# A change to a kernel

A Trainium2 kernel in raw Bass. Each change is traced through the code before it is run; then its result is given, and at the end why.

## The inputs

From the reference program:

~~~python
kernel_name = 'mk_dlrm_tower_d1_rec_r8_9862b5'
~~~

The reference program's inputs, by name, type and shape:

~~~text
dense_ctx: float32 [2048, 16]
ids: int32 [2048, 27]
tbl_0: float32 [125000, 128]
tbl_1: float32 [12500, 128]
tbl_2: float32 [12500, 128]
tbl_3: float32 [1250, 128]
tbl_4: float32 [1000, 128]
tbl_5: float32 [1000, 128]
tbl_6: float32 [12500, 128]
tbl_7: float32 [1000, 128]
tbl_8: float32 [12500, 128]
tbl_9: float32 [12500, 128]
tbl_10: float32 [1250, 128]
tbl_11: float32 [1000, 128]
tbl_12: float32 [1250, 128]
tbl_13: float32 [1000, 128]
tbl_14: float32 [1250, 128]
tbl_15: float32 [12500, 128]
tbl_16: float32 [1000, 128]
tbl_17: float32 [12500, 128]
tbl_18: float32 [1000, 128]
tbl_19: float32 [1250, 128]
tbl_20: float32 [1250, 128]
tbl_21: float32 [1000, 128]
tbl_22: float32 [1000, 128]
tbl_23: float32 [1000, 128]
tbl_24: float32 [1250, 128]
tbl_25: float32 [1000, 128]
tbl_26: float32 [1000, 128]
W_top1: float32 [367, 512]
b_top1: float32 [512]
W_top2: float32 [512, 256]
b_top2: float32 [256]
W_top3: float32 [256, 1]
~~~

## The kernel

This version passes the check below. Lines that stand in the diff are not repeated here, as marked.

~~~python
import concourse.bass as bass
from concourse import mybir
# ... lines 3 to 13 stand in the diff
LANE = CHUNK // GROUP
HALVES = CHUNK // P
COLS = GROUP * FEATURES
PAIRS = 2
PAIR_USED = GROUP // PAIRS * FEATURES
PAIR_COLS = 64
DIST = (FEATURES - 1) // 2
N_TILE = FEATURES // 3
PAIR_ROWS = N_TILE * DIST
# ... lines 23 to 48 stand in the diff
        def sbuf(name, shape, dt=fp32):
            return ctx.enter_context(nc.sbuf_tensor(name, shape, dt))
        def psum(name):
# ... lines 52 to 65 stand in the diff
        b1_sb = sbuf("b1_sb", [P, o1_tiles])
# ... lines 67 to 118 stand in the diff
                k0 += K_ROWS[k]
            sp.dma_start(w2_sb[:, :, :], w2.rearrange("(k p) o -> p k o", p=P)).then_inc(weights_in, 16)
# ... lines 121 to 239 stand in the diff
                pe.wait_ge(h1_ready, c + 1)
                for o in range(o2_tiles):
                    for k in range(o1_tiles):
                        last = nc.tensor.matmul(h2_ps[:, o * CHUNK:(o + 1) * CHUNK],
                                                w2_sb[:, k, o * P:(o + 1) * P], h1[:, k, :],
                                                start=(k == 0), stop=(k == o1_tiles - 1))
                last.then_inc(l2_full, 1)
# ... lines 247 to 279 stand in the diff
                last.then_inc(h1_ready, 1)
            def relu2(c):
                act.wait_ge(l2_full, c + 1)
                for o in range(o2_tiles):
# ... lines 284 to 346 stand in the diff
    return order
def kernel(**inputs):
    import numpy as np
    import concourse.bacc as bacc
    from concourse.bass_utils import run_bass_kernel_spmd
    def columns(v):
        return np.ascontiguousarray(np.asarray(v).reshape(-1, P).T)
    nc = bacc.Bacc("TRN2", target_bir_lowering=False, num_devices=1)
# ... lines 355 to 360 stand in the diff
        "b2": columns(inputs["b_top2"]),
        "w3": columns(inputs["W_top3"]),
    }
    for f in range(FEATURES):
        arrays[f"tbl_{f}"] = np.asarray(inputs[f"tbl_{f}"])
# ... lines 366 to 372 stand in the diff
~~~

## The check

Each version is built for the chip and then run in the instruction-level simulator with its race detector on. The run must end, and the outputs must be finite and agree with the reference within bounds. A version can fail by a data race, a semaphore race, a deadlock, NaN or inf, wrong values, a read of memory that it has not written, or a refusal by the build. The simulator fills memory that was never written with NaN and refuses most reads of bytes that still belong to an earlier tile.

## Change 1, to the kernel above

~~~diff
--- before.py
+++ after.py
@@ -3,11 +3,20 @@
 from contextlib import ExitStack
 BATCH = 2048
 FEATURES = 27
+TABLE_ROWS = [125000, 12500, 12500, 1250, 1000, 1000, 12500, 1000, 12500, 12500, 1250, 1000, 1250, 1000, 1250, 12500,
+              1000, 12500, 1000, 1250, 1250, 1000, 1000, 1000, 1250, 1000, 1000]
 DIM = 128
 DENSE = 16
 HIDDEN1 = 512
 HIDDEN2 = 256
 P = 128
+N_LOOKUP = 9
+LOOKUP_ROWS = min(TABLE_ROWS)
+LOOKUP = [f for f in range(FEATURES) if TABLE_ROWS[f] == LOOKUP_ROWS][:N_LOOKUP]
+GATHER = [f for f in range(FEATURES) if f not in LOOKUP]
+PART_ROWS = 8
+LOOKUP_PARTS = LOOKUP_ROWS // PART_ROWS
+ORDER = GATHER + LOOKUP
 CHUNK = 256
 N_CHUNKS = BATCH // CHUNK
 GROUP = 4
@@ -23,26 +32,38 @@
 DENSE_ROWS = (P - PAIR_ROWS, DENSE - (P - PAIR_ROWS), 0)
 K_ROWS = tuple(PAIR_ROWS + d for d in DENSE_ROWS)
 F_PER_SLOT = 4
-SLOT_FEATURES = [list(range(f, min(f + F_PER_SLOT, FEATURES))) for f in range(0, FEATURES, F_PER_SLOT)]
-SLOTS = [(h, g) for h in range(HALVES) for g in range(len(SLOT_FEATURES))]
-N_FILLS = len(SLOTS)
+SLOTS = [list(range(f, min(f + F_PER_SLOT, len(GATHER)))) for f in range(0, len(GATHER), F_PER_SLOT)]
+N_GATHERS = HALVES * len(SLOTS)
 T_PER_BANK = 4
 N_GRAMS = LANE // T_PER_BANK
-MIRROR = DIST
-X_ROWS = FEATURES + MIRROR
-def step_order(with_fill, with_mlp):
-    order, fills = [], 0
+X_ROWS = FEATURES + DIST
+UNIT_ROWS = 4
+UNITS_PER_TABLE = PART_ROWS // UNIT_ROWS
+N_UNITS = N_LOOKUP * UNITS_PER_TABLE
+UNIT_RING = 3
+LOOKUP_BANKS = 3
+STAGES = 4
+def step_order(with_gather, with_lookup):
+    order = []
+    gathers = iter(range(N_GATHERS))
+    def gather():
+        k = next(gathers, None)
+        if with_gather and k is not None:
+            order.append(("gather", k))
     for b in range(N_GRAMS):
         order.append(("gram", b))
-        if with_fill:
-            while fills * N_GRAMS < N_FILLS * (b + 1):
-                order.append(("fill", fills))
-                fills += 1
-        if with_mlp and b in (7, 10, 13):
-            order.append((("layer1", "layer2", "layer3")[(b - 7) // 3], 0))
+        if b % 5 == 4:
+            gather()
+    mlp = {3: "layer1", 5: "layer2", 7: "layer3"}
+    for k in range(N_LOOKUP):
+        if with_lookup:
+            order.append(("lookup", k))
+        if k in mlp:
+            order.append((mlp[k], 0))
+        gather()
     return order
-def dlrm_tower(nc, dense_t, ids, tables, w1, b1, w2, b2, w3, y_out):
-    fp32, i32 = mybir.dt.float32, mybir.dt.int32
+def dlrm_tower(nc, dense_t, ids, lookup_ids, tables, w1, b1, w2, b2, w3, y_out):
+    fp32, fp32r, i32 = mybir.dt.float32, mybir.dt.float32r, mybir.dt.int32
     ALU, ACT = mybir.AluOpType, mybir.ActivationFunctionType
     o1_tiles, o2_tiles = HIDDEN1 // P, HIDDEN2 // P
     with ExitStack() as ctx:
@@ -52,14 +73,19 @@
             return ctx.enter_context(nc.psum_tensor(name, [P, 512], fp32))
         def semaphore(name):
             return ctx.enter_context(nc.semaphore(name))
-        x_dram = [nc.dram_tensor(f"gram_dram{p}", [X_ROWS, FEATURES, GROUP, LANE], fp32, kind="Internal").ap()
-                  for p in range(2)]
+        x_dram = nc.dram_tensor("gram_dram", [X_ROWS, FEATURES, GROUP, LANE], fp32, kind="Internal").ap()
         identity = sbuf("identity", [P, P])
         index = [sbuf(f"index{p}", [P, HALVES, FEATURES], i32) for p in range(2)]
-        rows = [sbuf(f"rows{k}", [P, len(SLOT_FEATURES[g]) * DIM]) for k, (h, g) in enumerate(SLOTS)]
+        rows = [sbuf(f"rows{g}", [P, len(SLOTS[g]) * DIM]) for g in range(len(SLOTS))]
+        table_hi = sbuf("table_hi", [LOOKUP_PARTS, N_LOOKUP, PART_ROWS, DIM], fp32r)
+        table_lo = sbuf("table_lo", [LOOKUP_PARTS, N_LOOKUP, PART_ROWS, DIM], fp32r)
+        row_number_int = sbuf("row_number_int", [P, PART_ROWS], i32)
+        row_number = sbuf("row_number", [P, PART_ROWS])
+        ids_all = sbuf("ids_all", [P, N_LOOKUP, CHUNK], i32)
+        one_hot = [sbuf(f"one_hot{i}", [LOOKUP_PARTS, UNIT_ROWS, CHUNK], fp32r) for i in range(UNIT_RING)]
         emb = [sbuf(f"emb{p}", [P, LANE, PAIRS, PAIR_COLS]) for p in range(2)]
-        gram = [sbuf(f"gram{p}", [P, 2 * FEATURES, LANE]) for p in range(2)]
-        z = [sbuf(f"z{p}", [P, 3, CHUNK]) for p in range(2)]
+        gram = sbuf("gram", [P, PAIR_USED, LANE])
+        z = sbuf("z", [P, 3, CHUNK])
         w1_sb = sbuf("w1_sb", [P, 3, HIDDEN1])
         w2_sb = sbuf("w2_sb", [P, o1_tiles, HIDDEN2])
         w3_sb = sbuf("w3_sb", [P, o2_tiles])
@@ -67,52 +93,86 @@
         b2_sb = sbuf("b2_sb", [P, o2_tiles])
         h1 = sbuf("h1", [P, o1_tiles, CHUNK])
         h2 = sbuf("h2", [P, o2_tiles, CHUNK])
-        y_sb = [sbuf(f"y_sb{p}", [1, CHUNK]) for p in range(2)]
-        fill_ps = [psum(f"fill_ps{i}") for i in range(2)]
+        y_sb = sbuf("y_sb", [1, CHUNK])
+        gather_ps = psum("gather_ps")
+        lookup_bank = [psum(f"lookup_ps{i}") for i in range(2)]
+        lookup_ps = [lookup_bank[i % 2][:, i // 2 * CHUNK:(i // 2 + 1) * CHUNK] for i in range(LOOKUP_BANKS)]
         gram_ps = [psum(f"gram_ps{i}") for i in range(2)]
         h1_ps = [psum(f"h1_ps{i}") for i in range(2)]
         h2_ps = psum("h2_ps")
-        y_ps = psum("y_ps")
+        y_ps = h1_ps[0][0:1, 0:CHUNK]
         weights_in = semaphore("weights_in")
         ident_zero = semaphore("ident_zero")
-        ident_ready = semaphore("ident_ready")
+        consts_ready = semaphore("consts_ready")
+        row_number_ready = semaphore("row_number_ready")
+        stage_in = [semaphore(f"stage_in{i}") for i in range(STAGES)]
+        table_hi_ready = semaphore("table_hi_ready")
+        table_lo_ready = semaphore("table_lo_ready")
         pad_ready = semaphore("pad_ready")
         index_ready = [semaphore(f"index_ready{p}") for p in range(2)]
-        rows_in = [semaphore(f"rows_in{k}") for k in range(len(SLOTS))]
-        fill_full = semaphore("fill_full")
-        fill_out = semaphore("fill_out")
+        rows_in = [semaphore(f"rows_in{g}") for g in range(len(SLOTS))]
+        transposed = semaphore("transposed")
+        gather_out = semaphore("gather_out")
+        ids_ready = semaphore("ids_ready")
+        unit_ready = semaphore("unit_ready")
+        unit_free = semaphore("unit_free")
+        lookup_out = semaphore("lookup_out")
         gram_full = semaphore("gram_full")
         gram_out_act = semaphore("gram_out_act")
         gram_out_dve = semaphore("gram_out_dve")
-        x_written = [semaphore(f"x_written{p}") for p in range(2)]
-        z_ready = [semaphore(f"z_ready{p}") for p in range(2)]
+        x_written = semaphore("x_written")
+        z_ready = semaphore("z_ready")
         l1_full = semaphore("l1_full")
         h1_ready = semaphore("h1_ready")
         l2_full = semaphore("l2_full")
         h2_ready = semaphore("h2_ready")
         l3_full = semaphore("l3_full")
         y_ready = semaphore("y_ready")
-        y_stored = [semaphore(f"y_stored{p}") for p in range(2)]
+        y_stored = semaphore("y_stored")
         sp_passed = semaphore("sp_passed")
         pool_passed = semaphore("pool_passed")
+        ROWS_FREE = len(SLOTS)
+        GATHER_FREE = 1
+        LOOKUP_FREE = LOOKUP_BANKS
+        GRAM_FREE = 2
+        DMA_FREE = 16
         N_WEIGHTS = 7
-        X_WRITES = 2 * GROUP
-        Z_READS = 3 + 2
-        def gram_block(p, q, b):
-            return gram[p][64 * q:64 * q + 2 * FEATURES, :, b * T_PER_BANK:(b + 1) * T_PER_BANK]
-        def gram_block_ps(q, b):
-            src = gram_ps[b % 2][64 * q:64 * q + 2 * FEATURES, 0:T_PER_BANK * COLS]
-            return src.rearrange("m (t c) -> m c t", c=COLS)[:, q * 2 * FEATURES:(q + 1) * 2 * FEATURES, :]
+        X_WRITES = 16 * 2 * GROUP
+        Z_READS = 16 * 5
         def settle(engine):
             engine.sem_inc(sp_passed if engine is nc.sync else pool_passed, 1)
+        def gram_block(q, b):
+            return gram[64 * q:64 * q + PAIR_USED, :, b * T_PER_BANK:(b + 1) * T_PER_BANK]
+        def gram_block_ps(q, b):
+            src = gram_ps[b % 2][64 * q:64 * q + PAIR_USED, 0:T_PER_BANK * COLS]
+            return src.rearrange("m (t c) -> m c t", c=COLS)[:, q * PAIR_USED:(q + 1) * PAIR_USED, :]
+        def stage(i):
+            flat = emb[1][:, :, :, :].rearrange("p t q c -> p (t q c)")
+            return flat[0:LOOKUP_PARTS, i * PART_ROWS * DIM:(i + 1) * PART_ROWS * DIM]
         block = ctx.enter_context(nc.Block())
         @block.sync
         def _(sp):
+            sp.sem_inc(x_written, DMA_FREE)
+            sp.sem_inc(z_ready, DMA_FREE)
+            sp.sem_inc(y_stored, DMA_FREE)
             def load_index(c, p):
                 src = ids[bass.ds(c * CHUNK, CHUNK), :].rearrange("(h p) f -> p h f", p=P)
                 sp.dma_start(index[p][:, :, :], src).then_inc(index_ready[p], 16)
+            def load_ids(c):
+                src = lookup_ids[:, bass.ds(c * CHUNK, CHUNK)]
+                sp.dma_start(ids_all[:, :, :], src.partition_broadcast(P)).then_inc(ids_ready, 16)
+            def load_table(k):
+                src = tables[LOOKUP[k]].rearrange("(p r) d -> p (r d)", r=PART_ROWS)
+                sp.dma_start(stage(k % STAGES), src).then_inc(stage_in[k % STAGES], 16)
             load_index(0, 0)
+            load_ids(0)
+            for k in range(STAGES):
+                load_table(k)
             load_index(1, 1)
+            for k in range(STAGES, N_LOOKUP):
+                sp.wait_ge(table_hi_ready, k - STAGES + 1)
+                sp.wait_ge(table_lo_ready, k - STAGES + 1)
+                load_table(k)
             k0 = 0
             for k in range(3):
                 sp.dma_start(w1_sb[0:K_ROWS[k], k, :], w1[k0:k0 + K_ROWS[k], :]).then_inc(weights_in, 16)
@@ -121,119 +181,116 @@
             sp.dma_start(w3_sb[:, :], w3).then_inc(weights_in, 16)
             sp.dma_start(b1_sb[:, :], b1).then_inc(weights_in, 16)
             sp.dma_start(b2_sb[:, :], b2).then_inc(weights_in, 16)
-            def step(c, p, use, reload, reuse):
-                if reload:
-                    sp.wait_ge(fill_full, (c + 1) * N_FILLS)
+            sp.wait_ge(unit_ready, N_UNITS)
+            load_ids(1)
+            def step(c, p, prefetch):
+                if prefetch:
+                    sp.wait_ge(unit_ready, (c + 2) * N_UNITS)
+                    settle(sp)
+                    load_ids(c + 2)
+                    sp.wait_ge(transposed, (c + 1) * N_GATHERS + ROWS_FREE)
                     settle(sp)
                     load_index(c + 2, p)
-                sp.wait_ge(gram_out_act, (c + 1) * N_GRAMS)
-                sp.wait_ge(gram_out_dve, (c + 1) * N_GRAMS)
-                if reuse:
-                    sp.wait_ge(z_ready[p], use * 16 * Z_READS)
+                sp.wait_ge(gram_out_act, (c + 1) * N_GRAMS + GRAM_FREE)
+                sp.wait_ge(gram_out_dve, (c + 1) * N_GRAMS + GRAM_FREE)
+                settle(sp)
+                sp.wait_ge(z_ready, c * Z_READS + DMA_FREE)
                 settle(sp)
                 for s in range(GROUP):
                     r = 64 * (s // 2) + FEATURES * (s % 2)
                     cols = slice(FEATURES * (s % 2), FEATURES * (s % 2 + 1))
-                    sp.dma_start(x_dram[p][0:FEATURES, :, s, :], gram[p][r:r + FEATURES, cols, :]
-                                 ).then_inc(x_written[p], 16)
-                    sp.dma_start(x_dram[p][FEATURES:X_ROWS, :, s, :], gram[p][r:r + MIRROR, cols, :]
-                                 ).then_inc(x_written[p], 16)
-                sp.wait_ge(x_written[p], (use + 1) * 16 * X_WRITES)
-                settle(sp)
-                if reuse:
-                    sp.wait_ge(l1_full, c - 1)
+                    sp.dma_start(x_dram[0:FEATURES, :, s, :], gram[r:r + FEATURES, cols, :]
+                                 ).then_inc(x_written, 16)
+                    sp.dma_start(x_dram[FEATURES:X_ROWS, :, s, :], gram[r:r + DIST, cols, :]
+                                 ).then_inc(x_written, 16)
+                sp.wait_ge(l1_full, c + 1)
+                sp.wait_ge(x_written, (c + 1) * X_WRITES + DMA_FREE)
                 settle(sp)
                 row = FEATURES * CHUNK
                 for k in range(3):
                     n0 = k * N_TILE
-                    src = bass.AP(x_dram[p].tensor, (n0 + 1) * row + n0 * CHUNK,
+                    src = bass.AP(x_dram.tensor, (n0 + 1) * row + n0 * CHUNK,
                                   [[row + CHUNK, N_TILE], [row, DIST], [1, CHUNK]])
-                    sp.dma_start(z[p][0:PAIR_ROWS, k, :], src).then_inc(z_ready[p], 16)
-                sp.dma_start(z[p][PAIR_ROWS:K_ROWS[0], 0, :],
-                             dense_t[0:DENSE_ROWS[0], bass.ds(c * CHUNK, CHUNK)]).then_inc(z_ready[p], 16)
-                sp.dma_start(z[p][PAIR_ROWS:K_ROWS[1], 1, :],
-                             dense_t[DENSE_ROWS[0]:DENSE, bass.ds(c * CHUNK, CHUNK)]).then_inc(z_ready[p], 16)
-            def store(c, p):
-                sp.wait_ge(y_ready, c + 1)
+                    sp.dma_start(z[0:PAIR_ROWS, k, :], src).then_inc(z_ready, 16)
+                sp.dma_start(z[PAIR_ROWS:K_ROWS[0], 0, :],
+                             dense_t[0:DENSE_ROWS[0], bass.ds(c * CHUNK, CHUNK)]).then_inc(z_ready, 16)
+                sp.dma_start(z[PAIR_ROWS:K_ROWS[1], 1, :],
+                             dense_t[DENSE_ROWS[0]:DENSE, bass.ds(c * CHUNK, CHUNK)]).then_inc(z_ready, 16)
+                sp.wait_ge(y_ready, c + 2)
                 settle(sp)
                 sp.dma_start(y_out[bass.ds(c * CHUNK, CHUNK), :].rearrange("b o -> o b"),
-                             y_sb[p][:, :]).then_inc(y_stored[p], 16)
-            step(0, 0, 0, True, False)
-            step(1, 1, 0, True, False)
-            store(0, 0)
-            with sp.Fori(0, N_CHUNKS // 2 - 2) as i:
-                step(i * 2 + 2, 0, i + 1, True, True)
-                store(i * 2 + 1, 1)
-                step(i * 2 + 3, 1, i + 1, True, True)
-                store(i * 2 + 2, 0)
-            last = N_CHUNKS - 2
-            step(last, 0, last // 2, False, True)
-            store(last - 1, 1)
-            step(last + 1, 1, last // 2, False, True)
-            store(last, 0)
-            store(last + 1, 1)
-            for p in range(2):
-                sp.wait_ge(y_stored[p], 16 * N_CHUNKS // 2)
+                             y_sb[:, :]).then_inc(y_stored, 16)
+            with sp.Fori(0, N_CHUNKS // 2 - 1) as i:
+                step(i * 2, 0, True)
+                step(i * 2 + 1, 1, True)
+            step(N_CHUNKS - 2, 0, False)
+            step(N_CHUNKS - 1, 1, False)
+            sp.wait_ge(y_stored, 16 * N_CHUNKS + DMA_FREE)
         @block.gpsimd
         def _(pool):
+            def gathers(c, p, use):
+                pool.wait_ge(index_ready[p], (use + 1) * 16)
+                settle(pool)
+                for k in range(N_GATHERS):
+                    h, g = divmod(k, len(SLOTS))
+                    pool.wait_ge(transposed, c * N_GATHERS + k + 1)
+                    settle(pool)
+                    for j, n in enumerate(SLOTS[g]):
+                        f = ORDER[n]
+                        pool.indirect_dma_start(
+                            rows[g][:, j * DIM:(j + 1) * DIM], None, tables[f],
+                            bass.IndirectOffsetOnAxis(index[p][:, h, f:f + 1], 0)).then_inc(rows_in[g], 16)
+            nc.gpsimd.iota(row_number_int[:, :], [[1, PART_ROWS]], base=0, channel_multiplier=PART_ROWS
+                           ).then_inc(consts_ready, 1)
             nc.gpsimd.memset(identity[:, :], 0.0).then_inc(ident_zero, 1)
             pool.wait_ge(ident_zero, 1)
             nc.gpsimd.affine_select(out=identity[:, :], in_=identity[:, :], compare_op=ALU.not_equal, fill=1.0,
-                                    base=0, pattern=[[-1, P]], channel_multiplier=1).then_inc(ident_ready, 1)
-            def gathers(c, p, use, reuse):
-                pool.wait_ge(index_ready[p], (use + 1) * 16)
-                for k, (h, g) in enumerate(SLOTS):
-                    if reuse:
-                        pool.wait_ge(fill_full, (c - 1) * N_FILLS + k + 1)
-                        settle(pool)
-                    for j, f in enumerate(SLOT_FEATURES[g]):
-                        pool.indirect_dma_start(
-                            rows[k][:, j * DIM:(j + 1) * DIM], None, tables[f],
-                            bass.IndirectOffsetOnAxis(index[p][:, h, f:f + 1], 0)).then_inc(rows_in[k], 16)
-            gathers(0, 0, 0, False)
-            gathers(1, 1, 0, True)
-            with pool.Fori(0, N_CHUNKS // 2 - 1) as i:
-                gathers(i * 2 + 2, 0, i + 1, True)
-                gathers(i * 2 + 3, 1, i + 1, True)
+                                    base=0, pattern=[[-1, P]], channel_multiplier=1).then_inc(consts_ready, 1)
+            with pool.Fori(0, N_CHUNKS // 2) as i:
+                gathers(i * 2, 0, i)
+                gathers(i * 2 + 1, 1, i)
         @block.tensor
         def _(pe):
-            pe.wait_ge(ident_ready, 1)
-            def fill(c, k, lead):
-                h, g = SLOTS[k]
-                pe.wait_ge(rows_in[k], (c + 1) * 16 * len(SLOT_FEATURES[g]))
-                if not lead or k >= 2:
-                    pe.wait_ge(fill_out, c * N_FILLS + k - 1)
-                for j in range(len(SLOT_FEATURES[g])):
-                    last = nc.tensor.transpose(fill_ps[k % 2][:, j * P:(j + 1) * P],
-                                               rows[k][:, j * DIM:(j + 1) * DIM], identity[:, :])
-                last.then_inc(fill_full, 1)
-            def step(c, p, use, with_fill, with_mlp, lead):
-                pe.wait_ge(fill_out, (c + 1) * N_FILLS)
-                for what, b in step_order(with_fill, with_mlp):
-                    if what == "gram":
-                        if not lead or b >= 2:
-                            pe.wait_ge(gram_out_act, c * N_GRAMS + b - 1)
-                            pe.wait_ge(gram_out_dve, c * N_GRAMS + b - 1)
-                        for t in range(T_PER_BANK):
-                            group = emb[p][:, b * T_PER_BANK + t, :, :]
-                            last = nc.tensor.matmul(gram_ps[b % 2][:, t * COLS:(t + 1) * COLS],
-                                                    group.rearrange("d q c -> d (q c)"), group[:, :, 0:PAIR_USED],
-                                                    start=True, stop=True)
-                        last.then_inc(gram_full, 1)
-                    elif what == "fill":
-                        fill(c + 1, b, False)
-                    elif what == "layer1":
-                        layer1(c - 1, 1 - p, use)
-                    elif what == "layer2":
-                        layer2(c - 1)
-                    else:
-                        layer3(c - 1)
-            def layer1(c, p, uses):
-                pe.wait_ge(z_ready[p], uses * 16 * Z_READS)
+            pe.sem_inc(transposed, ROWS_FREE)
+            pe.sem_inc(unit_free, UNIT_RING)
+            pe.sem_inc(l1_full, 1)
+            def gather(c, k):
+                g = k % len(SLOTS)
+                pe.wait_ge(rows_in[g], (c * HALVES + k // len(SLOTS) + 1) * 16 * len(SLOTS[g]))
+                pe.wait_ge(gather_out, c * N_GATHERS + k + 1)
+                for j in range(len(SLOTS[g])):
+                    last = nc.tensor.transpose(gather_ps[:, j * P:(j + 1) * P],
+                                               rows[g][:, j * DIM:(j + 1) * DIM], identity[:, :])
+                last.then_inc(transposed, 1)
+            def lookup(c, k):
+                pe.wait_ge(lookup_out, c * N_LOOKUP + k + 1)
+                for u in range(UNITS_PER_TABLE):
+                    unit = k * UNITS_PER_TABLE + u
+                    pe.wait_ge(unit_ready, c * N_UNITS + unit + 1)
+                    for r in range(UNIT_ROWS):
+                        row = u * UNIT_ROWS + r
+                        for table in (table_hi, table_lo):
+                            last = nc.tensor.matmul(lookup_ps[k % LOOKUP_BANKS], table[:, k, row, :],
+                                                    one_hot[unit % UNIT_RING][:, r, :],
+                                                    start=(row == 0 and table is table_hi),
+                                                    stop=(row == PART_ROWS - 1 and table is table_lo))
+                    last.then_inc(unit_free, 1)
+            def gram_bank(c, p, b):
+                pe.wait_ge(gram_out_act, c * N_GRAMS + b + 1)
+                pe.wait_ge(gram_out_dve, c * N_GRAMS + b + 1)
+                for t in range(T_PER_BANK):
+                    group = emb[p][:, b * T_PER_BANK + t, :, :]
+                    last = nc.tensor.matmul(gram_ps[b % 2][:, t * COLS:(t + 1) * COLS],
+                                            group.rearrange("d q c -> d (q c)"), group[:, :, 0:PAIR_USED],
+                                            start=True, stop=True)
+                last.then_inc(gram_full, 1)
+            def layer1(c):
+                pe.wait_ge(z_ready, (c + 1) * Z_READS + DMA_FREE)
+                pe.wait_ge(y_ready, c + 1)
                 for o in range(o1_tiles):
                     for k in range(3):
                         last = nc.tensor.matmul(h1_ps[o // 2][:, (o % 2) * CHUNK:(o % 2 + 1) * CHUNK],
-                                                w1_sb[0:K_ROWS[k], k, o * P:(o + 1) * P], z[p][0:K_ROWS[k], k, :],
+                                                w1_sb[0:K_ROWS[k], k, o * P:(o + 1) * P], z[0:K_ROWS[k], k, :],
                                                 start=(k == 0), stop=(k == 2))
                 last.then_inc(l1_full, 1)
             def layer2(c):
@@ -247,33 +304,63 @@
             def layer3(c):
                 pe.wait_ge(h2_ready, c + 1)
                 for k in range(o2_tiles):
-                    last = nc.tensor.matmul(y_ps[0:1, 0:CHUNK], w3_sb[:, k:k + 1], h2[:, k, :],
+                    last = nc.tensor.matmul(y_ps, w3_sb[:, k:k + 1], h2[:, k, :],
                                             start=(k == 0), stop=(k == o2_tiles - 1))
                 last.then_inc(l3_full, 1)
-            for k in range(N_FILLS):
-                fill(0, k, True)
-            pe.wait_ge(pad_ready, 1)
-            step(0, 0, 0, True, False, True)
+            def step(c, p, with_gather, with_lookup):
+                pe.wait_ge(gather_out, (c + 1) * N_GATHERS + GATHER_FREE)
+                pe.wait_ge(lookup_out, (c + 1) * N_LOOKUP + LOOKUP_FREE)
+                for what, k in step_order(with_gather, with_lookup):
+                    if what == "gram":
+                        gram_bank(c, p, k)
+                    elif what == "gather":
+                        gather(c + 1, k)
+                    elif what == "lookup":
+                        lookup(c + 2, k)
+                    elif what == "layer1":
+                        layer1(c)
+                    elif what == "layer2":
+                        layer2(c)
+                    else:
+                        layer3(c)
+            for k in range(N_LOOKUP):
+                pe.wait_ge(table_hi_ready, k + 1)
+                pe.wait_ge(table_lo_ready, k + 1)
+                lookup(0, k)
+            for k in range(N_LOOKUP):
+                lookup(1, k)
+            pe.wait_ge(consts_ready, 2)
+            for k in range(N_GATHERS):
+                gather(0, k)
+            pe.wait_ge(pad_ready, 2)
             pe.wait_ge(weights_in, 16 * N_WEIGHTS)
             with pe.Fori(0, N_CHUNKS // 2 - 1) as i:
-                step(i * 2 + 1, 1, i + 1, True, True, False)
-                step(i * 2 + 2, 0, i + 1, True, True, False)
-            step(N_CHUNKS - 1, 1, N_CHUNKS // 2, False, True, False)
-            layer1(N_CHUNKS - 1, 1, N_CHUNKS // 2)
-            layer2(N_CHUNKS - 1)
-            layer3(N_CHUNKS - 1)
+                step(i * 2, 0, True, True)
+                step(i * 2 + 1, 1, True, True)
+            step(N_CHUNKS - 2, 0, True, False)
+            step(N_CHUNKS - 1, 1, False, False)
         @block.scalar
         def _(act):
-            def fill_copy(c, p, k):
-                h, g = SLOTS[k]
-                f0, nf = SLOT_FEATURES[g][0], len(SLOT_FEATURES[g])
-                act.wait_ge(fill_full, c * N_FILLS + k + 1)
+            act.sem_inc(gather_out, GATHER_FREE)
+            act.sem_inc(lookup_out, LOOKUP_FREE)
+            act.sem_inc(gram_out_act, GRAM_FREE)
+            act.sem_inc(y_ready, 1)
+            def copy_gather(c, p, k):
+                h, g = divmod(k, len(SLOTS))
+                n0, n = SLOTS[g][0], len(SLOTS[g])
+                act.wait_ge(transposed, c * N_GATHERS + k + 1 + ROWS_FREE)
                 dst = emb[p][:, :, h, 0:PAIR_USED].rearrange("d t (s f) -> d f s t", f=FEATURES)
-                nc.scalar.activation(dst[:, f0:f0 + nf, :, :],
-                                     fill_ps[k % 2][:, 0:nf * P].rearrange("d (f s t) -> d f s t", f=nf, s=2),
-                                     ACT.Copy).then_inc(fill_out, 1)
+                nc.scalar.activation(dst[:, n0:n0 + n, :, :],
+                                     gather_ps[:, 0:n * P].rearrange("d (f s t) -> d f s t", f=n, s=2),
+                                     ACT.Copy).then_inc(gather_out, 1)
+            def copy_lookup(c, p, k):
+                act.wait_ge(unit_free, c * N_UNITS + (k + 1) * UNITS_PER_TABLE + UNIT_RING)
+                dst = emb[p][:, :, :, 0:PAIR_USED].rearrange("d t q (s f) -> d f q s t", f=FEATURES)
+                nc.scalar.activation(dst[:, len(GATHER) + k, :, :, :],
+                                     lookup_ps[k % LOOKUP_BANKS].rearrange("d (q s t) -> d q s t", q=PAIRS, t=LANE),
+                                     ACT.Copy).then_inc(lookup_out, 1)
             def relu1(c):
-                act.wait_ge(l1_full, c + 1)
+                act.wait_ge(l1_full, c + 2)
                 for o in range(o1_tiles):
                     last = nc.scalar.activation(h1[:, o, :], h1_ps[o // 2][:, (o % 2) * CHUNK:(o % 2 + 1) * CHUNK],
                                                 ACT.Relu, bias=b1_sb[:, o:o + 1])
@@ -284,63 +371,100 @@
                     last = nc.scalar.activation(h2[:, o, :], h2_ps[:, o * CHUNK:(o + 1) * CHUNK],
                                                 ACT.Relu, bias=b2_sb[:, o:o + 1])
                 last.then_inc(h2_ready, 1)
-            def copy_y(c, p, use, reuse):
+            def copy_y(c):
                 act.wait_ge(l3_full, c + 1)
-                if reuse:
-                    act.wait_ge(y_stored[p], use * 16)
-                nc.scalar.activation(y_sb[p][:, :], y_ps[0:1, 0:CHUNK], ACT.Copy).then_inc(y_ready, 1)
-            def step(c, p, use, with_fill, with_mlp, reuse_gram, reuse_y):
-                if reuse_gram:
-                    act.wait_ge(x_written[p], use * 16 * X_WRITES)
-                for what, b in step_order(with_fill, with_mlp):
+                act.wait_ge(y_stored, c * 16 + DMA_FREE)
+                nc.scalar.activation(y_sb[:, :], y_ps, ACT.Copy).then_inc(y_ready, 1)
+            def step(c, p, with_gather, with_lookup):
+                act.wait_ge(x_written, c * X_WRITES + DMA_FREE)
+                for what, k in step_order(with_gather, with_lookup):
                     if what == "gram":
-                        act.wait_ge(gram_full, c * N_GRAMS + b + 1)
-                        nc.scalar.activation(gram_block(p, 0, b), gram_block_ps(0, b), ACT.Copy
+                        act.wait_ge(gram_full, c * N_GRAMS + k + 1)
+                        nc.scalar.activation(gram_block(0, k), gram_block_ps(0, k), ACT.Copy
                                              ).then_inc(gram_out_act, 1)
-                    elif what == "fill":
-                        fill_copy(c + 1, 1 - p, b)
+                    elif what == "gather":
+                        copy_gather(c + 1, 1 - p, k)
+                    elif what == "lookup":
+                        copy_lookup(c + 2, p, k)
                     elif what == "layer1":
-                        relu1(c - 1)
+                        relu1(c)
                     elif what == "layer2":
-                        relu2(c - 1)
+                        relu2(c)
                     else:
-                        copy_y(c - 1, 1 - p, use - 1 + p if reuse_y else 0, reuse_y)
-            for k in range(N_FILLS):
-                fill_copy(0, 0, k)
+                        copy_y(c)
+            def table_high(k):
+                act.wait_ge(stage_in[k % STAGES], (k // STAGES + 1) * 16)
+                nc.scalar.activation(table_hi[:, k, :, :].rearrange("p r d -> p (r d)"), stage(k % STAGES), ACT.Copy
+                                     ).then_inc(table_hi_ready, 1)
+            for k in range(N_LOOKUP):
+                table_high(k)
+                if k >= 2:
+                    copy_lookup(0, 0, k - 2)
+            for k in range(N_LOOKUP - 2, N_LOOKUP):
+                copy_lookup(0, 0, k)
+            act.wait_ge(table_lo_ready, N_LOOKUP)
+            for k in range(N_LOOKUP):
+                copy_lookup(1, 1, k)
+            for k in range(N_GATHERS):
+                copy_gather(0, 0, k)
             act.wait_ge(weights_in, 16 * N_WEIGHTS)
-            step(0, 0, 0, True, False, False, False)
-            step(1, 1, 0, True, True, False, False)
-            step(2, 0, 1, True, True, True, False)
-            with act.Fori(0, N_CHUNKS // 2 - 2) as i:
-                step(i * 2 + 3, 1, i + 1, True, True, True, True)
-                step(i * 2 + 4, 0, i + 2, True, True, True, True)
-            step(N_CHUNKS - 1, 1, N_CHUNKS // 2 - 1, False, True, True, True)
-            relu1(N_CHUNKS - 1)
-            relu2(N_CHUNKS - 1)
-            copy_y(N_CHUNKS - 1, 1, N_CHUNKS // 2 - 1, True)
+            with act.Fori(0, N_CHUNKS // 2 - 1) as i:
+                step(i * 2, 0, True, True)
+                step(i * 2 + 1, 1, True, True)
+            step(N_CHUNKS - 2, 0, True, False)
+            step(N_CHUNKS - 1, 1, False, False)
         @block.vector
         def _(dve):
-            for p in range(2):
-                last = nc.vector.memset(emb[p][:, :, :, PAIR_USED:], 0.0)
-            last.then_inc(pad_ready, 1)
-            def step(c, p, use, reuse):
-                if reuse:
-                    dve.wait_ge(x_written[p], use * 16 * X_WRITES)
+            dve.sem_inc(gram_out_dve, GRAM_FREE)
+            def unit(c, u):
+                k, u0 = divmod(u, UNITS_PER_TABLE)
+                dve.wait_ge(unit_free, c * N_UNITS + u + 1)
+                for r in range(UNIT_ROWS):
+                    row = u0 * UNIT_ROWS + r
+                    last = nc.vector.tensor_scalar(one_hot[u % UNIT_RING][:, r, :], ids_all[0:LOOKUP_PARTS, k, :],
+                                                   row_number[0:LOOKUP_PARTS, row:row + 1], None, ALU.is_equal)
+                last.then_inc(unit_ready, 1)
+            nc.vector.memset(emb[0][:, :, :, PAIR_USED:], 0.0).then_inc(pad_ready, 1)
+            dve.wait_ge(consts_ready, 1)
+            nc.vector.tensor_copy(row_number[:, :], row_number_int[:, :]).then_inc(row_number_ready, 1)
+            dve.wait_ge(row_number_ready, 1)
+            dve.wait_ge(ids_ready, 16)
+            for k in range(N_LOOKUP):
+                dve.wait_ge(table_hi_ready, k + 1)
+                nc.vector.tensor_tensor(table_lo[:, k, :, :].rearrange("p r d -> p (r d)"), stage(k % STAGES),
+                                        table_hi[:, k, :, :].rearrange("p r d -> p (r d)").bitcast(fp32),
+                                        ALU.subtract).then_inc(table_lo_ready, 1)
+                for u in range(UNITS_PER_TABLE):
+                    unit(0, k * UNITS_PER_TABLE + u)
+            dve.wait_ge(table_lo_ready, N_LOOKUP)
+            nc.vector.memset(emb[1][:, :, :, PAIR_USED:], 0.0).then_inc(pad_ready, 1)
+            dve.wait_ge(ids_ready, 2 * 16)
+            for u in range(N_UNITS):
+                unit(1, u)
+            def step(c, with_lookup):
+                dve.wait_ge(x_written, c * X_WRITES + DMA_FREE)
                 for b in range(N_GRAMS):
                     dve.wait_ge(gram_full, c * N_GRAMS + b + 1)
-                    nc.vector.tensor_copy(gram_block(p, 1, b), gram_block_ps(1, b)).then_inc(gram_out_dve, 1)
-            step(0, 0, 0, False)
-            step(1, 1, 0, False)
+                    nc.vector.tensor_copy(gram_block(1, b), gram_block_ps(1, b)).then_inc(gram_out_dve, 1)
+                    if with_lookup and b in (8, 11, 14):
+                        if b == 8:
+                            dve.wait_ge(ids_ready, (c + 3) * 16)
+                        unit(c + 2, (b - 8) // 3)
+                if with_lookup:
+                    for u in range(UNIT_RING, N_UNITS):
+                        unit(c + 2, u)
             with dve.Fori(0, N_CHUNKS // 2 - 1) as i:
-                step(i * 2 + 2, 0, i + 1, True)
-                step(i * 2 + 3, 1, i + 1, True)
+                step(i * 2, True)
+                step(i * 2 + 1, True)
+            step(N_CHUNKS - 2, False)
+            step(N_CHUNKS - 1, False)
 def layer1_row_order():
     order, dense = [], FEATURES * (FEATURES - 1) // 2
     for k in range(3):
         for n in range(k * N_TILE, (k + 1) * N_TILE):
             for distance in range(1, DIST + 1):
                 m = (n + distance) % FEATURES
-                hi, lo = max(n, m), min(n, m)
+                hi, lo = max(ORDER[n], ORDER[m]), min(ORDER[n], ORDER[m])
                 order.append(hi * (hi - 1) // 2 + lo)
         order += list(range(dense, dense + DENSE_ROWS[k]))
         dense += DENSE_ROWS[k]
@@ -355,6 +479,7 @@
     arrays = {
         "dense_t": np.ascontiguousarray(np.asarray(inputs["dense_ctx"]).T),
         "ids": np.asarray(inputs["ids"]),
+        "lookup_ids": np.ascontiguousarray(np.asarray(inputs["ids"]).T[LOOKUP]),
         "w1": np.ascontiguousarray(np.asarray(inputs["W_top1"])[layer1_row_order()]),
         "b1": columns(inputs["b_top1"]),
         "w2": np.asarray(inputs["W_top2"]),
@@ -366,7 +491,7 @@
     aps = {k: nc.dram_tensor(k, v.shape, mybir.dt.from_np(v.dtype), kind="ExternalInput").ap()
            for k, v in arrays.items()}
     y = nc.dram_tensor("y", (BATCH, 1), mybir.dt.float32, kind="ExternalOutput").ap()
-    dlrm_tower(nc, aps["dense_t"], aps["ids"], [aps[f"tbl_{f}"] for f in range(FEATURES)],
+    dlrm_tower(nc, aps["dense_t"], aps["ids"], aps["lookup_ids"], [aps[f"tbl_{f}"] for f in range(FEATURES)],
                aps["w1"], aps["b1"], aps["w2"], aps["b2"], aps["w3"], y)
     result = run_bass_kernel_spmd(nc, [arrays], core_ids=[0])
     return result.results[0]["y"]
~~~

### Trace

1. Hunks in order.
- Constants: nine 1000-row tables become `LOOKUP`, 18 features stay in `GATHER`. `SLOTS` has 5 entries, `N_GATHERS`=10, `N_UNITS`=18, `UNIT_RING`=3, `LOOKUP_BANKS`=3. `step_order` is rewritten.
- Buffers: `table_hi`, `table_lo`, `ids_all` and `one_hot` are new; `gram`, `z`, `y_sb` and `x_dram` become single; `rows` shrinks.
- PSUM: `gather_ps` (one bank), two `lookup_bank`s cut into three regions, and `y_ps` inside `h1_ps[0]`.
- Semaphores: several get an initial credit (`ROWS_FREE`, `GATHER_FREE`, `LOOKUP_FREE`, `GRAM_FREE`, `DMA_FREE`, `UNIT_RING` or 1).
- Sync: `load_ids`, `load_table`, new `step`. Pool: iota, gathers through 5 slots. PE: `gather`, `lookup`, mlp in the same step. ACT: `table_high`, `copy_lookup`. DVE: `unit`, table split.
- Host: `ORDER` in `layer1_row_order`, and `lookup_ids`.

2. Space. Bytes per partition: identity 512, index 432, rows 9216, two tables 73728, ids_all 9216, one_hot 12288, emb 65536, gram 13824, z 3072, w1 6144, w2 4096, h1 4096, h2 2048, y 1024, the rest about 150. That is about 205,400 bytes, near 200.6 KiB, below the 208 KiB usable. PSUM is 1+2+2+2+1 = 8 banks. Both fit.

3. Does staging in `emb[1]` clash with its real use? Four stages take 4096 of 8192 elements. Load k=4 waits `table_hi_ready`≥1 and `table_lo_ready`≥1, so stage 0 has been read; k=8 waits for 5 of each. The `emb[1]` pad memset follows `dve.wait_ge(table_lo_ready, N_LOOKUP)`, and DVE has already waited for 9 `table_hi_ready`. `copy_lookup(1, 1, 0)` follows `act.wait_ge(table_lo_ready, N_LOOKUP)`. Closed.

4. Gather ring. `step_order` offers gathers at b=4,9,14 and after each of nine lookups: 12 chances, 10 used. Pool waits `transposed` ≥ c*10+k+1 with 5 credits, so gather k waits for transpose k-5, its slot's last reader. `rows_in[g]` reaches (2c+h+1)*16*n, as PE asks. `gather_ps` with one credit makes transpose k wait for copy k-1. The index reload waits for (c+1)*10+5, all of chunk c. These hold.

5. One-hot ring. Unit u waits `unit_free` ≥ 18c+u+1 with 3 credits, hence unit u-3 has been consumed. 18 mod 3 is 0, so slots line up across chunks. DVE makes units 0,1,2 at b=8,11,14 and units 3..17 afterwards. `ids_all` is reloaded after `unit_ready` (c+2)*18, and DVE waits `ids_ready` (c+3)*16. For c=0 these are 36 and 48. No overwrite of ids in use.

6. Values. Row p*8+r matches the iota with `channel_multiplier=PART_ROWS`, and 125 partitions cover 1000 rows. Lookup columns are q*128+s*64+t, matching half h=q and lane column s*64+t of the gathers. `layer1_row_order` maps slots through `ORDER`, and the Gram matrix is symmetric. hi plus lo restores the entry closely. All terms are finite.

7. Chunk chain. ACT and DVE write `gram` after `x_written` ≥ 128c+16, so chunk c-1's writes have landed. `x_dram` is rewritten after `z_ready` ≥ 80c+16. `z` is rewritten after `l1_full` ≥ c+1, which with one credit means layer1(c-1). PE layer1(c) needs `z_ready` ≥ 80(c+1)+16 and `y_ready` ≥ c+1, so `y_ps` in `h1_ps[0]` has been read. Layer3 follows `h2_ready`, hence relu1. Sync's store waits `y_ready` ≥ c+2. No cycle appears: PE and ACT walk the same `step_order`. In the prologue lookup k needs copy k-3, which ACT issues after `table_high(k-1)`.

8. Emb reuse. `copy_lookup(c+2, p, k)` writes `emb[p]` after ACT has waited for all 16 `gram_full` of chunk c, so PE has read it. PE begins step c after `gather_out` 10(c+1)+1 and `lookup_out` 9(c+1)+3, which cover every copy of chunk c. Pads are covered by `pad_ready` 2.

9. Lookup PSUM. `lookup_ps = [lookup_bank[i % 2][:, i // 2 * CHUNK:...]` gives: region 0 = bank A columns 0–255, region 1 = bank B columns 0–255, region 2 = bank A columns 256–511. For k=0..8 the banks are A,B,A,A,B,A,A,B,A. Does `start=True` of lookup 3 damage lookup 2? It clears bits, not data, and lookup 2's group has ended. Values survive.

10. Are ACT's read and PE's write in bank A kept apart? PE waits `lookup_out` ≥ 9c+k+1; less 3 credits that is k-2 copies of the chunk, copy k-3 done. Take k=3, c=1: PE needs copy 0 only, plus `unit_ready` for unit 6, and unit 6 needs unit 3 freed, which happened in lookup 1. Lookup 2's last matmul increments `unit_free`, which releases `copy_lookup(1, 1, 2)` reading bank A columns 256–511 over 128 partitions. At that moment PE may start lookup 3 into bank A columns 0–255 over the same partitions. No semaphore stands between copy 2 and lookup 3. The same holds for k=5/6, for k=8 with the next chunk's k=0, and for lookup 2 against copy 0.

11. Does the hardware rule cover disjoint columns? The Trainium skill's PSUM page says a TensorE write and a ScalarE read in one bank and 32-partition quadrant collide even at disjoint columns, with an error and wrong reader data, and asks for guards by bank. Elsewhere the printed code obeys this: `gram_ps` alternates banks and splits ACT and DVE by quadrants 0–1 and 2–3; `gather_ps`, `h1_ps` and `h2_ps` are filled whole, then read.

12. Weighing. The byte-level chains of steps 3 to 8 close. The lookup ring grants three credits over two banks, so a PE write and an ACT read in one bank are unordered every chunk, and the pair 2→3 is adjacent in time. The forecast is a PSUM bank conflict reported as a data race. The remaining doubt is whether the detector works by bank or by bytes; by bytes alone the regions are disjoint and the version would pass.

Verdict before the run: it fails with a data race (chance of passing: 42 in 100).

### Result

The version failed with a data race.

~~~text
PsumBankConflict: PSUM bank conflict (core 0): PE WRITE(lookup_ps0) and the earlier Activation READ(lookup_ps0) both use PSUM bank 1, partitions 0-31, and nothing orders them: the earlier instruction is Activation instruction #4 and engine PE is only synchronized with Activation instructions through #3.
Prior Instruction I-2339 : ACT Activation wait:S[unit_free]>=5 out=[dt.float32@emb0_set+18:[[8192, 128], [64, 2], [27, 2], [128, 64]]] in=[dt.float32@lookup_ps0_set:[[512, 128], [1, 256]], 0, 1, 0] func=ActivationFunctionType.Copy  update:S[lookup_out]++1
Current Instruction I-656 :  PE Matmult wait:S[unit_ready]>=5 out=[dt.float32@lookup_ps0_set+256:[[512, 128], [1, 256]]] in=[dt.float32r@one_hot1_set:[[1024, 125], [1, 256]], dt.float32r@table_hi_set+2048:[[9216, 125], [1, 128]]] start_tensor_calc=True stop_tensor_calc=False tile_size=(128, 128) tile_position=(0, 0) 
~~~

## Trying a fix

Step 10's last pair: lookup 2 against copy 0. ACT's `unit_free`>=5 is `copy_lookup(0, 0, 0)`; PE's `unit_ready`>=5, `table_hi_set+2048` and column 256 are `lookup(0, 2)`. `LOOKUP_BANKS = 3` is the slip: two banks allow two credits, alternating across the nine-lookup chunk seam too.

~~~diff
--- before.py
+++ after.py
@@ -42,5 +42,5 @@
 N_UNITS = N_LOOKUP * UNITS_PER_TABLE
 UNIT_RING = 3
-LOOKUP_BANKS = 3
+LOOKUP_BANKS = 2
 STAGES = 4
 def step_order(with_gather, with_lookup):
@@ -263,5 +263,5 @@
                                                rows[g][:, j * DIM:(j + 1) * DIM], identity[:, :])
                 last.then_inc(transposed, 1)
-            def lookup(c, k):
+            def lookup(c, p, k):
                 pe.wait_ge(lookup_out, c * N_LOOKUP + k + 1)
                 for u in range(UNITS_PER_TABLE):
@@ -271,5 +271,5 @@
                         row = u * UNIT_ROWS + r
                         for table in (table_hi, table_lo):
-                            last = nc.tensor.matmul(lookup_ps[k % LOOKUP_BANKS], table[:, k, row, :],
+                            last = nc.tensor.matmul(lookup_ps[(p * N_LOOKUP + k) % LOOKUP_BANKS], table[:, k, row, :],
                                                     one_hot[unit % UNIT_RING][:, r, :],
                                                     start=(row == 0 and table is table_hi),
@@ -317,5 +317,5 @@
                         gather(c + 1, k)
                     elif what == "lookup":
-                        lookup(c + 2, k)
+                        lookup(c + 2, p, k)
                     elif what == "layer1":
                         layer1(c)
@@ -327,7 +327,7 @@
                 pe.wait_ge(table_hi_ready, k + 1)
                 pe.wait_ge(table_lo_ready, k + 1)
-                lookup(0, k)
+                lookup(0, 0, k)
             for k in range(N_LOOKUP):
-                lookup(1, k)
+                lookup(1, 1, k)
             pe.wait_ge(consts_ready, 2)
             for k in range(N_GATHERS):
@@ -358,5 +358,5 @@
                 dst = emb[p][:, :, :, 0:PAIR_USED].rearrange("d t q (s f) -> d f q s t", f=FEATURES)
                 nc.scalar.activation(dst[:, len(GATHER) + k, :, :, :],
-                                     lookup_ps[k % LOOKUP_BANKS].rearrange("d (q s t) -> d q s t", q=PAIRS, t=LANE),
+                                     lookup_ps[(p * N_LOOKUP + k) % LOOKUP_BANKS].rearrange("d (q s t) -> d q s t", q=PAIRS, t=LANE),
                                      ACT.Copy).then_inc(lookup_out, 1)
             def relu1(c):
~~~

With two credits, the wait for `lookup_out` 9c+k+1 proves copy k-2 done, the last reader of that bank. Nine is odd, so `p * N_LOOKUP` flips the bank each chunk, and lookup 0 differs from the previous lookup 8. In the prologue copy k-2 follows `table_high(k)`, which needs no later lookup, so no cycle appears. No memory is added. A later fault, in the gathers or the values, may still be hidden. Chance of passing: 77 in 100.

The patched version passed the check.

The run confirms that the two-bank ring passes the check, detector included; the patched version was not run on a chip. The patch cures the fault. It gives up the third region and one lookup of run-ahead: columns 256–511 of both lookup banks now lie unused. The later faults that the forecast feared did not show on these inputs. No other printed place needs the same repair.

## Why change 1 failed

The deciding rule is the Trainium skill's PSUM page: TensorE and ScalarE may not touch one bank × quadrant at once, even at disjoint columns. Before the change, `fill` took `fill_ps[k % 2]` as whole banks, and its `fill_out` wait covered copy k-2, that bank's last reader. On a chip an actual overlap would harm the run: the page measured `PSUM_COLLISION` and wrong reader data.

The trace in hindsight. Steps 9 to 11 decided it.

One claim in step 10 is too wide: "k=8 with the next chunk's k=0". It holds for chunk 0 to chunk 1 in the prologue. Later, gram banks lie between, and `gram_bank` at b=2 waits for an ACT gram copy issued after `copy_lookup` 8. Likewise lookup 2 against copy 0 is open in the prologue, but inside the loop the `gather_out` wait of the gather after lookup 1 covers copy 0.

The seam still matters to the repair: with nine lookups, `k % 2` alone would send lookups 8 and 0 to one bank, and `lookup(1, 0)` would wait for copy 7 and not for copy 8. The patched version's `p * N_LOOKUP` prevents that.

The result settles step 12's doubt: the detector works by bank and partitions.

To carry over. When a change packs several ring slots into fewer PSUM banks, check the ring's credits per bank × quadrant and not per column range: a TensorE write to one half conflicts with a ScalarE read of the other unless a wait orders them.
